# A change to a kernel

A Trainium2 kernel in raw Bass. Each change is traced through the code before it is run; then its result is given, and at the end why.

## The inputs

The reference program's inputs, by name, type and shape:

~~~text
x: float32 [4, 512, 512]
ctx_1024: float32 [4, 512, 256]
L0_attn_wq: float32 [512, 512]
L0_attn_wk: float32 [512, 512]
L0_attn_wv: float32 [512, 512]
L0_attn_wo: float32 [512, 512]
L0_attn_fq1_w: float32 [32, 32]
L0_attn_fq1_b: float32 [32]
L0_attn_fq2_w: float32 [32, 32]
L0_attn_fq2_b: float32 [32]
L0_attn_fk1_w: float32 [32, 32]
L0_attn_fk1_b: float32 [32]
L0_attn_fk2_w: float32 [32, 32]
L0_attn_fk2_b: float32 [32]
L0_attn_norm_w: float32 [32]
L0_xattn_in_proj_w: float32 [512, 256]
L0_xattn_conv_w: float32 [512, 1, 4]
L0_xattn_conv_b: float32 [512]
L0_xattn_x_proj_w: float32 [48, 512]
L0_xattn_dt_proj_w: float32 [512, 16]
L0_xattn_dt_proj_b: float32 [512]
L0_xattn_A_log: float32 [512, 16]
L0_xattn_D: float32 [512]
L0_ffn_gate_w: float32 [2048, 512]
L0_ffn_gate_b: float32 [2048]
L0_ffn_val_w: float32 [2048, 512]
L0_ffn_val_b: float32 [2048]
L0_ffn_out_w: float32 [512, 2048]
L0_ffn_out_b: float32 [512]
~~~

## The kernel

This version passes the check below. Parts that the changes do not touch are left out, as marked.

~~~python
from contextlib import ExitStack
import concourse.bass as bass
from concourse import mybir
fp32 = mybir.dt.float32
bf16 = mybir.dt.bfloat16
fp8 = mybir.dt.float8e4
ALU = mybir.AluOpType
ACT = mybir.ActivationFunctionType
AX = mybir.AxisListType
P = 128
BATCH, L, D = 4, 512, 512
CTX = 256
HEADS, DK = 16, 32
GROUPS = HEADS * DK // P
HPG = P // DK
TT = L // P
KT = D // P
N = 16
RANK = 16
TAPS = 4
# ... lines 21 to 24 left out
WPC = WCH // 3
SCALE = DK ** -0.5
# ... lines 27 to 30 left out
UNITS = 2 * N
TOTAL = BATCH * UNITS
W_IN, W_MISC, W_ATTN = 16 * 9, 16 * 9, 16 * 4
SETUP_V = 15
class Signal:
    def __init__(self, ctx, nc, name, per_row):
        self.sem = ctx.enter_context(nc.semaphore(name))
        self.per_row = per_row
    def at(self, b, n=None):
        return self.sem, b * self.per_row + (self.per_row if n is None else n)
class Banks:
    def __init__(self, ctx, nc, name, count, products):
        self.banks = [ctx.enter_context(nc.psum_tensor(f"{name}{k}", [P, 512], fp32)) for k in range(count)]
        self.full_sem = [ctx.enter_context(nc.semaphore(f"{name}{k}_full")) for k in range(count)]
        self.drained_sem = [ctx.enter_context(nc.semaphore(f"{name}{k}_drained")) for k in range(count)]
        self.place, self.order = {}, [key for key, _ in products]
        used, last = [0] * count, [-1] * count
        for i, (key, allowed) in enumerate(products):
            k = min(allowed, key=lambda k: last[k])
            assert key not in self.place
            self.place[key] = (k, used[k])
            used[k] += 1
            last[k] = i
        self.emitted = 0
    def begin(self, *key):
        assert self.order[self.emitted] == key, (self.order[self.emitted], key)
        self.emitted += 1
    def bank(self, *key):
        return self.banks[self.place[key][0]]
    def full(self, *key):
        return self.full_sem[self.place[key][0]]
    def drained(self, *key):
        return self.drained_sem[self.place[key][0]]
    def free_at(self, *key):
        k, r = self.place[key]
        return self.drained_sem[k], r
    def full_at(self, *key):
        k, r = self.place[key]
        return self.full_sem[k], r + 1
    def drained_at(self, *key):
        k, r = self.place[key]
        return self.drained_sem[k], r + 1
    def all_full_at(self, *keys):
        last = {}
        for key in keys:
            k, r = self.place[key]
            last[k] = max(last.get(k, -1), r)
        return [(self.full_sem[k], r + 1) for k, r in last.items()]
    def all_drained_at(self, *keys):
        last = {}
        for key in keys:
            k, r = self.place[key]
            last[k] = max(last.get(k, -1), r)
        return [(self.drained_sem[k], r + 1) for k, r in last.items()]
def quarters(half):
    return (2 * half, 2 * half + 1)
def front_products(b):
    return [(b, "xin", e) for e in range(KT)] + [(b, "xdbl")]
def attention_products(b):
    out = []
    for g in range(GROUPS):
        out += [(b, m, g) for m in ("q1", "q2", "k1", "k2")]
        if g + 1 < GROUPS:
            out += [(b, "q", g + 1)]
        if g:
            out += [(b, "ms", g - 1)]
        if b + 1 < BATCH and g == 2:
            out += [(b + 1, "dt", 0), (b + 1, "dt", 1)]
        out += [(b, "kfT", g), (b, "S", g, 0), (b, "S", g, 1), (b, "kv", g)]
        if g + 1 < GROUPS:
            out += [(b, "k", g + 1)]
        out += [(b, "o", g), (b, "S", g, 2), (b, "S", g, 3)]
        if g + 1 < GROUPS:
            out += [(b, "v", g + 1)]
        if b == 0 and g == 1:
            out += [(0, "gsum")]
    return out
def ffn_products(f, b):
    out = [(f, "rT")] + [(f, "xqT", k) for k in range(KT)]
    for t in range(TT):
# ... lines 111 to 115 left out
                out += [(f, "hT", t - 1, j) for j in quarters(c - 1)]
        if t:
# ... lines 118 to 136 stand in the diff
        out += on(every, [(f, "yT", t) for t in range(TT)])
        out += on(every, ffn_products(f, b if b < BATCH else None))
        if b < BATCH:
            out += on(every, [(b, "q", 0), (b, "k", 0)])
        out += on(every, [(f, "hT", TT - 1, j) for j in quarters(0)])
        if b + 1 < BATCH:
# ... lines 143 to 149 stand in the diff
    return out
FIRST_POINTS = [("r", i) for i in range(4)] + [("a", g, i) for g in range(GROUPS) for i in range(7)]
LATER_POINTS = ([("r", i) for i in range(8)]
                + [("f", t, i) for t in range(TT) for i in range(2 if t else 3)]
                + [("a", g, i) for g in range(GROUPS) for i in (0, 2, 4, 6)][:-1])
assert len(FIRST_POINTS) == len(LATER_POINTS) == UNITS
# ... lines 156 to 161 stand in the diff
def decoder_layer(nc, x, ctxT, wqT, wkT, wvT, woT, fmaps, fbias, normw, inT, convw, convb, xpT, dtpT, dtb, alog,
                  dskip, wffn, ffbias, outb, ident, ident16, id96, causal, headones, out, parts):
    ctx = ExitStack()
    with ctx:
        def sb(name, shape, dt=fp32):
            return ctx.enter_context(nc.sbuf_tensor(name, shape, dt))
        def signal(name, per_row):
            return Signal(ctx, nc, name, per_row)
        def once(name):
            return ctx.enter_context(nc.semaphore(name))
        WQ, WK, WV, WO = (sb(n, [P, KT, D]) for n in ("WQ", "WK", "WV", "WO"))
# ... lines 173 to 175 left out
        NW = sb("NW", [P, 1])
        WIN = sb("WIN", [P, CTX // P, D])
# ... lines 178 to 189 stand in the diff
        ZROW = sb("ZROW", [32, P], bf16)
        OUTB = sb("OUTB", [P, D])
        IDF = sb("IDF", [P, P])
# ... lines 193 to 203 left out
        ONEC = sb("ONEC", [P, 1])
        XBC = sb("XBC", [2 * N + RANK, L])
# ... lines 206 to 216 stand in the diff
        OT = sb("OT", [P, KT, L])
        ARENA = sb("ARENA", [P, 6144])
        CT = X1[:, 0:CTX // P, :]
        DECAY, decay_before, turn = [], [], 0
        for u in range(TOTAL):
            point = (LATER_POINTS if u >= UNITS else FIRST_POINTS)[u % UNITS]
# ... lines 223 to 237 left out
        KFN = part(3072, 512).rearrange("p (c d) -> p c d", c=TT)
        V = [part(3584 + 512 * i, 512).rearrange("p (c d) -> p c d", c=TT) for i in range(2)]
# ... lines 240 to 245 left out
        Z = part(0, 2048).rearrange("p (t d) -> p t d", t=TT)
        KVB = part(5632, 384).rearrange("p (c d) -> p c d", c=3)
        XQT = part(1024, 1024, bf16).rearrange("p (k t) -> p k t", k=KT)
        G = [part(2048 + 512 * i, 512) for i in range(2)]
        HT = part(3072, 1024, bf16).rearrange("p (k t) -> p k t", k=HK)
# ... lines 251 to 265 left out
        RSTD = sb("RSTD", [P, TT])
# ... lines 267 to 277 left out
        ABS = sb("ABS", [P, WCH])
        ASUM = sb("ASUM", [P, 3])
# ... lines 280 to 287 stand in the diff
        w_attn = once("w_attn")
        bias_parts = once("bias_parts")
# ... lines 290 to 306 left out
        u_ready = signal("u_ready", KT)
# ... lines 308 to 312 left out
        ln_ready = signal("ln_ready", KT)
        sp_step = signal("sp_step", 3 * KT)
# ... lines 315 to 331 stand in the diff
        nmr_step = signal("nmr_step", 1)
        xn_ready = signal("xn_ready", TT)
        kv_step = signal("kv_step", GROUPS)
        kv_ready = signal("kv_ready", GROUPS)
# ... lines 336 to 342 stand in the diff
        rp_step = signal("rp_step", 5)
        h_step = signal("h_step", 6 * TT)
        hr_ready = signal("hr_ready", 2 * TT)
        bias_added = signal("bias_added", 1)
        block = ctx.enter_context(nc.Block())
        @block.sync
        def _(sp):
            def context(b):
                sp.dma_start(CT, ctxT[b].rearrange("(k p) t -> p k t", p=P)).then_inc(ctx_loaded.sem, 16)
            def c_row(u):
# ... lines 353 to 361 stand in the diff
            def load_abs(i):
                if i >= len(ABS_STAGE):
                    sp.wait_ge(abs_done, i - len(ABS_STAGE) + 1)
                sp.dma_start(ABS_STAGE[i % len(ABS_STAGE)], wffn[i]).then_inc(w_abs[i % len(ABS_STAGE)], 16)
            def load_tern(j):
                before = [m for m in range(j) if tern_buffer(m) == tern_buffer(j)]
                if before:
                    sp.wait_ge(tern_done, before[-1] + 1)
                else:
                    sp.wait_ge(abs_done, WCH)
                sp.dma_start(TERN_STAGE[tern_buffer(j)], wffn[j]).then_inc(w_tern[tern_buffer(j)], 16)
            def residual_rows(b):
                if b + 1 < BATCH:
                    sp.wait_ge(*sp_step.at(b + 1, 6))
                else:
                    sp.wait_ge(*R.drained_at(b - 1, "yT", TT - 1))
                sp.dma_start(X1[:, :, :], x[b].rearrange("(t p) d -> p t d", p=P)).then_inc(x_loaded.sem, 16)
            def result_rows(f, t):
                sp.wait_ge(*R.drained_at(f, "O", t))
                sp.dma_start(out[f, t * P:(t + 1) * P, :], X2[:, t, :]).then_inc(out_stored.sem, 16)
            context(0)
# ... lines 383 to 389 stand in the diff
            for dst, src in ((IDF[:, :], ident), (IDB[:, :], ident16), (CAUSAL[:, :], causal),
                             (HONES[:, :], headones), (FM[:, :, :], fmaps),
                             (FB[:, :], fbias), (NW[:, :], normw), (OUTB[:, :], outb.partition_broadcast(P)),
                             (BIAS[:, :], ffbias)):
                sp.dma_start(dst, src).then_inc(w_misc, 16)
            for dst, src in ((WQ, wqT), (WK, wkT), (WV, wvT), (WO, woT)):
                sp.dma_start(dst[:, :, :], src.rearrange("(k p) n -> p k n", p=P)).then_inc(w_attn, 16)
            for i in range(len(ABS_STAGE)):
                load_abs(i)
# ... lines 399 to 408 stand in the diff
            sp.wait_ge(parts_stored, 16 * 3)
            for g in range(2):
# ... lines 411 to 419 stand in the diff
                if j == 15:
                    for m in range(4):
# ... lines 422 to 426 left out
            for b in range(1, BATCH):
                f = b - 1
                sp.wait_ge(*R.full_at(f, "o", GROUPS - 1))
                sp.dma_start(XB, x[b].rearrange("(t p) d -> p t d", p=P)).then_inc(xb_loaded.sem, 16)
                for j in range(UNITS):
                    if j == 10:
                        if b + 1 < BATCH:
                            sp.wait_ge(*R.drained_at(f, "yT", TT - 1))
                            context(b + 1)
                        else:
                            residual_rows(b)
                    if j in (13, 15, 18, 20):
# ... lines 439 to 446 stand in the diff
                result_rows(BATCH - 1, t)
            sp.wait_ge(*out_stored.at(BATCH - 1))
        @block.tensor
        def _(pe):
            def product(key, terms, ready=()):
                R.begin(*key)
                for r in (R.free_at(*key), *ready):
                    pe.wait_ge(*r)
                for n, (o, lhs, rhs, start) in enumerate(terms):
                    last = pe.matmul(o, lhs, rhs, start=start, stop=n == len(terms) - 1)
                last.then_inc(R.full(*key), 1)
            def over_k(o, pairs):
                return [(o, lhs, rhs, n == 0) for n, (lhs, rhs) in enumerate(pairs)]
            def xin(b, e):
                key = (b, "xin", e)
                product(key, over_k(R.bank(*key)[:, :], [(WIN[:, k, e * P:(e + 1) * P], CT[:, k, :])
                                                         for k in range(CTX // P)]),
                        [ctx_loaded.at(b)])
            def xdbl(b):
                key = (b, "xdbl")
                product(key, over_k(R.bank(*key)[0:2 * N + RANK, :], [(WXP[:, k, :], U[:, k, :]) for k in range(KT)]),
# ... lines 468 to 474 stand in the diff
                R.begin(*key)
                for r in (R.free_at(*key), *ready):
                    pe.wait_ge(*r)
                for i in range(KT):
                    last = pe.transpose(o[:, i * P:(i + 1) * P], source(i), IDF[:, :])
                last.then_inc(R.full(*key), 1)
            def normed_T(b, k):
                transposes((b, "xnT", k), lambda t: XB[:, t, k * P:(k + 1) * P], [xn_ready.at(b)])
            def qk(b, name, g):
                w, key = {"q": WQ, "k": WK}[name], (b, name, g)
                product(key, over_k(R.bank(*key)[:, :],
                                    [(w[:, k, g * P:(g + 1) * P], XNT[:, k, :]) for k in range(KT)]),
                        R.all_drained_at(*((b, "xnT", k) for k in range(KT))))
            def v(b, g):
# ... lines 489 to 492 left out
                for t in range(TT):
                    for k in range(KT):
                        last = pe.matmul(o[:, t * P:(t + 1) * P], XNT[:, k, t * P:(t + 1) * P],
                                         WV[:, k, g * P:(g + 1) * P], start=k == 0, stop=k == KT - 1)
                last.then_inc(R.full(*key), 1)
            def feature(b, i, g):
                key = (b, ("q1", "q2", "k1", "k2")[i], g)
                src, of = ((QT, "q"), (KTT, "k"))[i // 2]
                product(key, over_k(R.bank(*key)[:, :], [(FM[:, i, :], src)]), [R.drained_at(b, of, g)])
            def keys_T(b, g):
                transposes((b, "kfT", g), lambda c: KF[:, c * P:(c + 1) * P], [R.drained_at(b, "k2", g)])
            def kv(b, g):
# ... lines 505 to 509 left out
                for c in range(TT - 1):
                    last = pe.matmul(o[:, c * P:(c + 1) * P], KFN[:, c, :], V[(g + 1) % 2][:, c, :], start=True, stop=True)
                last.then_inc(R.full(*key), 1)
            def scores(b, g, h):
# ... lines 514 to 519 left out
                for c in range(TT):
                    last = pe.matmul(o[:, c * P:(c + 1) * P], KF[rows, c * P:(c + 1) * P],
                                     QF[rows, c * P:(c + 1) * P], start=True, stop=True)
                last.then_inc(R.full(*key), 1)
            def attend(b, g, pair):
# ... lines 525 to 536 left out
                for c in range(TT):
                    for h in heads:
                        rows = slice(DK * h, DK * (h + 1))
                        last = pe.matmul(o[rows, c * P:(c + 1) * P], V[(g + 1) % 2][:, c, rows],
                                         ST[h % 2][:, c * P:(c + 1) * P], start=False, stop=True,
                                         skip_group_check=True)
                if pair:
                    last.then_inc(R.full(*key), 1)
            def mean_square(b, g):
                key = (b, "ms", g)
                product(key, over_k(R.bank(*key)[:, :], [(HONES[:, :], OT[:, g, :])]), [sq_ready.at(b, g + 1)])
            def project(b, t):
                key = (b, "wo", t)
                product(key, over_k(R.bank(*key)[:, :],
                                    [(OT[:, k, t * P:(t + 1) * P], WO[:, k, :]) for k in range(KT)]),
                        [R.drained_at(b, "o", GROUPS - 1)])
            def mixer_T(b, t):
                transposes((b, "yT", t), lambda e: Z[:, e, t * P:(t + 1) * P], [yg_ready.at(b)])
            def spread_b(u):
                b, _, n = unit(u)
                if u >= 2:
                    pe.wait_ge(*dbu_done.at(0, u - 1))
                if u % UNITS == 0:
# ... lines 560 to 587 stand in the diff
                R.begin(*key)
                pe.wait_ge(*R.free_at(*key))
                pe.wait_ge(*rp_step.at(f))
                for t in range(TT):
                    last = pe.transpose(o[:, t * P:(t + 1) * P], RP[:, t, :, :].rearrange("p g r -> p (g r)"),
                                        IDB[:, :])
                last.then_inc(R.full(*key), 1)
            def rows_T(f, k):
                transposes((f, "xqT", k), lambda t: OT[:, t, k * P:(k + 1) * P], [xr_ready.at(f)])
            def up(f, t, c):
# ... lines 598 to 601 left out
                for i, m in enumerate(("G", "V")):
# ... lines 603 to 608 left out
                    for k in range(KT):
                        w = W8[:, WPC * i + 2 * k + c // 2, (c % 2) * 512:(c % 2) * 512 + 512]
                        last = pe.matmul(o, XQT[:, k, t * P:(t + 1) * P], w, start=False, stop=k == KT - 1)
                    last.then_inc(R.full(*key), 1)
# ... lines 613 to 615 left out
            def down(f, t):
# ... lines 617 to 621 left out
                pe.matmul(o[:, 0:2], ZROW[:, :], ZROW[:, 0:2], start=True, stop=False,
                          skip_group_check=True)
                for k in range(HK):
                    last = pe.matmul(o, HT[:, k, :], W8[:, 2 * WPC + k // 2, (k % 2) * 512:(k % 2) * 512 + 512],
                                     start=False, stop=k == HK - 1, skip_group_check=True)
                last.then_inc(R.full(*key), 1)
# ... lines 628 to 686 left out
            def step(b, f):
                new = b is not None
                front = new and b + 1 < BATCH
                mean_square(f, GROUPS - 1)
# ... lines 691 to 696 left out
                if new:
                    units(b, "r", 1)
                    units(b, "r", 2)
                    for k in range(KT):
# ... lines 701 to 708 stand in the diff
                units(b, "r", 6)
                scales_T(f)
# ... lines 711 to 745 left out
        def _(act):
            def drain(key, dst, src):
                act.wait_ge(*R.full_at(*key))
                act.activation(dst, src, ACT.Copy).then_inc(R.drained(*key), 1)
            def tap(b, e):
# ... lines 751 to 753 left out
                act.activation(U[:, e, :], R.bank(b, "xin", e)[:, :], ACT.Identity, bias=CB[:, e:e + 1],
                               scale=CW[:, e, TAPS - 1:TAPS]).then_inc(tap_done.sem, 1)
            def silu_u(b, e):
                act.wait_ge(*R.drained_at(b, "xin", e))
                act.activation(U[:, e, :], U[:, e, :], ACT.Silu).then_inc(u_ready.sem, 1)
            def rstd(b, i):
# ... lines 760 to 762 left out
                act.activation(RSTD[:, :], LNV[:, :], ACT.Exp, scale=-0.5).then_inc(ln_rstd[i].sem, 1)
            def step_size(b, e):
# ... lines 765 to 768 left out
                act.activation(ex, R.bank(*key)[:, :], ACT.Abs, bias=DTB[:, e:e + 1]).then_inc(dt_raw.sem, 1)
                act.activation(DT[:, e, :], R.bank(*key)[:, :], ACT.Relu, bias=DTB[:, e:e + 1])\
                   .then_inc(R.drained(*key), 1)
                act.wait_ge(*dt_raw.at(b, e + 1))
                act.activation(ex, ex, ACT.Exp, scale=-1.0).then_inc(ex_ready.sem, 1)
            def logs(b, e):
                if b:
                    act.wait_ge(*dbu_done.at(b - 1, N * (e // 2 + 1)))
                act.wait_ge(*ex_ready.at(b, e + 1))
                act.activation(DU[:, e, :], EXS[e], ACT.Square, bias=SHIFTC[:, :], scale=THIRD_ROOT)\
                   .then_inc(series_ready.sem, 1)
                act.activation(LOGS[e], EXS[e], ACT.Ln, bias=ONEC[:, :]).then_inc(ln_ready.sem, 1)
            def decay(u):
                b, h, n = unit(u)
# ... lines 783 to 785 left out
                elif decay_before[u] is not None:
                    act.wait_ge(*scan_done.at(0, decay_before[u] + 1))
                to = decay_of(u)
                for i in range(2):
# ... lines 790 to 805 stand in the diff
                    return
# ... lines 807 to 816 stand in the diff
                    for m in tern_at(j - 1):
                        ternary(m)
            def values(b, g):
                drain((b, "v", g), V[(g + 1) % 2].rearrange("p c d -> p (c d)"), R.bank(b, "v", g)[:, :])
            def first_factor(b, g, i):
                name, dst = (("q1", T1), ("k1", T2))[i]
                act.wait_ge(*R.full_at(b, name, g))
                act.activation(dst, R.bank(b, name, g)[:, :], ACT.Identity, bias=FB[:, 2:3] if i else FBS[:, :],
                               scale=1.0 if i else SCALE).then_inc(R.drained(b, name, g), 1)
# ... lines 826 to 828 left out
            def rms(b, g):
                key = (b, "ms", g)
                act.wait_ge(*R.full_at(*key))
                act.activation(OT[:, g, :], R.bank(*key)[:, :], ACT.Ln, bias=EPSC[:, :], scale=1.0 / DK)\
                   .then_inc(R.drained(*key), 1)
                act.wait_ge(*R.drained_at(*key))
                act.activation(OT[:, g, :], OT[:, g, :], ACT.Exp, scale=-0.5).then_inc(rms_ready.sem, 1)
            def gate_z(b, t):
                act.wait_ge(*nmr_step.at(b, 1))
                act.activation(Z[:, t, :], X1[:, t, :], ACT.Silu, bias=NMR[:, t:t + 1],
                               scale=RSTD[:, t:t + 1]).then_inc(sz_ready.sem, 1)
# ... lines 840 to 889 left out
            def x_proj(b):
                drain((b, "xdbl"), XBC[:, :], R.bank(b, "xdbl")[0:2 * N + RANK, :])
            def attention(b, f):
# ... lines 893 to 922 left out
                square(b, GROUPS - 1)
            def first_row():
# ... lines 925 to 936 left out
                    step_size(0, e)
                    logs(0, e - 1)
# ... lines 939 to 946 stand in the diff
                units(0, "r", 1)
                values(0, 0)
                units(0, "r", 2)
                for e in range(KT):
                    tap(1, e)
                units(0, "r", 3)
# ... lines 953 to 958 stand in the diff
                new = b is not None
                front = new and b + 1 < BATCH
                rms(f, GROUPS - 1)
                if new:
# ... lines 963 to 965 left out
                    units(b, "r", 1)
                    rstd(b, 0)
# ... lines 968 to 975 stand in the diff
                exp_and_log()
                if new:
                    normed_columns(b)
                units(b, "r", 3)
                units(b, "r", 4)
                units(b, "r", 5)
# ... lines 982 to 988 stand in the diff
                units(b, "r", 7)
                rows_T(f)
                if new:
                    for i in (10, 11, 12):
                        decay(b * UNITS + i)
                    act.preload_act_table_set("silu_and_others")
                for t in range(TT):
# ... lines 996 to 1004 left out
                    if new:
                        round_hidden(f, t)
                        if t == 1:
                            exp_and_log()
                            for i in (13, 14, 15, 16):
                                decay(b * UNITS + i)
# ... lines 1011 to 1016 stand in the diff
                    decay(b * UNITS + 17)
                    decay(b * UNITS + 18)
# ... lines 1019 to 1029 left out
            act.activation(ACOL[:, :, :], ACOL[:, :, :], ACT.Exp).then_inc(setup_a, 1)
            act.wait_ge(setup_v, 5)
            first_row()
            for b in range(1, BATCH):
                step(b, b - 1)
            step(None, BATCH - 1)
        @block.gpsimd
        def _(pool):
            def bias(f):
                pool.wait_ge(*xn2_ready.at(f))
                pool.tensor_tensor(X2[:, :, :], X2[:, :, :], OUTB[:, :].unsqueeze(1).broadcast_to([P, TT, D]),
# ... lines 1041 to 1054 stand in the diff
                    bias(u // UNITS - 1)
            bias(BATCH - 1)
        @block.vector
        def _(dve):
            def setup():
                done = 0
                def step(ins, hold=True):
                    nonlocal done
                    done += 1
                    ins.then_inc(setup_v, 1)
                    if hold:
                        dve.wait_ge(setup_v, done)
                step(dve.memset(EPSC[:, :], EPS), False)
                step(dve.memset(ONEC[:, :], 1.0), False)
                step(dve.memset(MAGICC[:, :], MAGIC), False)
                step(dve.memset(MAGICN[:, :], -MAGIC), False)
                step(dve.memset(SHIFTC[:, :], -0.75 * THIRD_ROOT), False)
                step(dve.memset(ONES, 1.0), False)
                for i in range(len(DEC)):
                    step(dve.memset(DEC[i][:, :, 0:1], 0.0), False)
                step(dve.memset(RP[:, :, :, :], 0.0), False)
                dve.wait_ge(setup_a, 1)
                step(dve.tensor_scalar(ACOL[:, :, :], ACOL[:, :, :], -1.0, None, ALU.mult), False)
                return step
            def split_biases():
                def step(ins):
                    nonlocal done
                    done += 1
                    ins.then_inc(bias_parts, 1)
# ... lines 1084 to 1090 stand in the diff
                step(dve.tensor_tensor(BREST[:, :], BREST[:, :], BPART[:, 1, :], ALU.subtract))
                step(dve.tensor_copy(BPART[:, 2, :], BREST[:, :]))
            def more_setup(step):
                dve.wait_ge(w_misc, W_MISC)
                step(dve.tensor_scalar(FBS[:, :], FB[:, 0:1], SCALE, None, ALU.mult), False)
                dve.wait_ge(w_attn, W_ATTN)
                step(dve.tensor_scalar(WO[:, :, :], WO[:, :, :], NW[:, 0:1], None, ALU.mult), False)
                step(dve.memset(ZROW[:, :], 0.0), False)
# ... lines 1099 to 1107 left out
            def normed(b, i, src, ready):
                dve.wait_ge(*ln_rstd[i].at(b))
                dst = src if i == 0 else OT
                for t in range(TT):
                    dve.tensor_scalar(dst[:, t, :], src[:, t, :], MV[:, t, 0:1], RSTD[:, t:t + 1],
                                      ALU.subtract, ALU.mult).then_inc(ready.sem, 1)
            def conv(b, e):
                dve.wait_ge(*tap_done.at(b, e + 1))
                x_in = R.bank(b, "xin", e)
                for s in range(1, TAPS):
                    if s > 1:
                        dve.wait_ge(*conv_step.at(b, e * (TAPS - 2) + s - 1))
                    ins = dve.scalar_tensor_tensor(U[:, e, s:], x_in[:, 0:L - s], CW[:, e, TAPS - 1 - s:TAPS - s],
                                                   U[:, e, s:], ALU.mult, ALU.add)
                    ins.then_inc(conv_step.sem if s < TAPS - 1 else R.drained(b, "xin", e), 1)
            def split(b):
                bc = BC3[b % 2]
                dve.wait_ge(*R.drained_at(b, "xdbl"))
                dve.tensor_copy(bc[0:32, :], XBC[0:32, :]).then_inc(split_step.sem, 1)
                dve.wait_ge(*split_step.at(b, 1))
                dve.tensor_tensor(BCR, XBC[0:32, :], bc[0:32, :], ALU.subtract).then_inc(split_step.sem, 1)
# ... lines 1129 to 1135 left out
            def softplus(b, e):
                ex, s, lg = EXS[e], DU[:, e, :], LOGS[e]
                dve.wait_ge(*series_ready.at(b, e + 1))
                dve.scalar_tensor_tensor(s, s, 1.0 - 0.75 ** 2 / 3, ex, ALU.add, ALU.mult).then_inc(sp_step.sem, 1)
                dve.wait_ge(*ln_ready.at(b, e + 1))
                dve.scalar_tensor_tensor(lg, ex, SMALL, lg, ALU.is_lt, ALU.add).then_inc(sp_step.sem, 1)
# ... lines 1142 to 1145 left out
                dve.tensor_tensor(DT[:, e, :], DT[:, e, :], s, ALU.add).then_inc(dt_ready.sem, 1)
                dve.wait_ge(*dt_ready.at(b, e + 1))
                dve.tensor_tensor(s, DT[:, e, :], U[:, e, :], ALU.mult).then_inc(du_ready.sem, 1)
            def inputs_b(u):
# ... lines 1150 to 1157 stand in the diff
            def scan(u):
                dve.wait_ge(*dbu_done.at(0, u + 1))
                dve.wait_ge(*da_ready.at(0, u + 1))
                w = flat(W[u % 4])
                dve.tensor_tensor_scan(w, flat(decay_of(u)), w, 0.0, ALU.mult, ALU.add).then_inc(scan_done.sem, 1)
            def units(b, *point):
# ... lines 1164 to 1167 left out
                if u + 1 < TOTAL:
# ... lines 1169 to 1182 left out
            def states(b, g):
# ... lines 1184 to 1188 left out
                dve.tensor_tensor(KVB[:, 1, :], KVB[:, 1, :], KVB[:, 0, :], ALU.add).then_inc(kv_step.sem, 1)
                dve.wait_ge(*kv_step.at(b, g + 1))
                dve.tensor_tensor(KVB[:, 2, :], KVB[:, 2, :], KVB[:, 1, :], ALU.add).then_inc(kv_ready.sem, 1)
# ... lines 1192 to 1201 left out
            def row_scales(f):
# ... lines 1203 to 1210 left out
                dve.tensor_scalar(SXQ[:, :], RIN[:, :], 127.0, None, ALU.mult).then_inc(q_step.sem, 1)
# ... lines 1212 to 1258 left out
            def round_hidden(f, t):
                dve.wait_ge(*h_step.at(f, 6 * (t + 1)))
                for half in range(2):
                    h = hidden_half(t, half)
                    dve.tensor_scalar(h, h, HAM[:, 3, t:t + 1], MAGIC, ALU.mult, ALU.add).then_inc(hr_ready.sem, 1)
            def result(f, t):
# ... lines 1265 to 1267 left out
                dve.scalar_tensor_tensor(X2[:, t, :], R.bank(f, "O", t)[:, :], SHO[:, t:t + 1], X2[:, t, :],
                                         ALU.mult, ALU.add).then_inc(R.drained(f, "O", t), 1)
# ... lines 1270 to 1273 left out
            def ternary_scales():
# ... lines 1275 to 1279 left out
                dve.tensor_scalar(GA127[:, :], GAM[:, :], 1.0 / 127, None, ALU.mult).then_inc(gam_step, 1)
                dve.wait_ge(gam_step, 3)
            def ternary(j):
# ... lines 1283 to 1285 left out
                dve.tensor_scalar(src, src, GAI[:, w:w + 1], MAGIC, ALU.mult, ALU.add).then_inc(tern_step, 1)
                dve.wait_ge(tern_step, 2 * j + 1)
                dve.tensor_scalar(src, src, MAGIC - 1.0, MAGIC + 1.0, ALU.max, ALU.min).then_inc(tern_step, 1)
            def residual(f, t):
# ... lines 1290 to 1292 left out
                dve.tensor_tensor(X1[:, t, :], R.bank(f, "wo", t)[:, :], X1[:, t, :], ALU.add)\
                   .then_inc(R.drained(f, "wo", t), 1)
            def gate_shift(f):
                dve.wait_ge(*ln_rstd[1].at(f))
                dve.scalar_tensor_tensor(NMR[:, :], MV[:, :, 0], -1.0, RSTD[:, :], ALU.mult, ALU.mult)\
# ... lines 1298 to 1305 stand in the diff
                    dve.wait_ge(*out_stored.at(f - 1))
                dve.tensor_tensor(X2[:, t, :], R.bank(f, "yT", t)[:, :], X1[:, t, :], ALU.add)\
# ... lines 1308 to 1313 left out
            def attention(b):
                for g in range(GROUPS):
# ... lines 1316 to 1356 left out
            def step(b, f):
# ... lines 1358 to 1433 left out
def kernel(**inputs):
# ... lines 1435 to 1439 left out
    at = {k[8:]: v for k, v in a.items() if k.startswith("L0_attn_")}
# ... lines 1441 to 1452 left out
    rows = dict(
# ... lines 1454 to 1459 left out
        dtb=columns(mx["dt_proj_b"]), alog=columns(mx["A_log"]), dskip=columns(mx["D"]),
# ... lines 1461 to 1477 left out
~~~

## The check

Each version is built for the chip and then run in the instruction-level simulator with its race detector on. The run must end, and the outputs must be finite and agree with the reference within bounds. A version can fail by a data race, a semaphore race, a deadlock, NaN or inf, wrong values, a read of memory that it has not written, or a refusal by the build. The simulator fills memory that was never written with NaN and refuses most reads of bytes that still belong to an earlier tile. The race detector takes semaphore waits and drains, with what follows from them, as order. Queue order serves between TensorE's matmuls and transposes, except in the row-tile case below; on another engine it does not order a compute instruction's write after an earlier compute instruction's read, whatever the distance. It also counts as data races, when nothing orders them, two engines on one PSUM bank and 32-partition quadrant, reads included; two matmuls from different row tiles of one tiling mode into one bank and quadrant; and two Pool instructions in which different Q7 cores both read or both write the same 16 partitions, the cores being counted from each operand's start partition. A wait on an engine's compute instruction covers its earlier compute instructions. Most reads of SBUF or PSUM bytes last written under another tensor's name are refused, padding included.

## Change 1, to the kernel above

~~~diff
--- before.py
+++ after.py
@@ -118,19 +118,19 @@
             out += [(f, "O", t - 1)]
     return out
 def all_products():
-    every, three, last = (0, 1, 2, 3), (0, 1, 2), (3,)
+    every, five, last = (0, 1, 2, 3, 4, 5), (0, 1, 2, 3, 4), (5,)
     def on(banks, keys):
         return [(key, banks) for key in keys]
     def attention(b):
-        return [(key, last if key[1] == "o" else three) for key in attention_products(b)]
+        return [(key, last if key[1] == "o" else five) for key in attention_products(b)]
     out = on(every, front_products(0) + [(0, "dt", e) for e in range(KT)] + [(0, "xnT", k) for k in range(KT)])
-    out += on(three, [(0, "q", 0), (0, "k", 0), (0, "v", 0)] + front_products(1))
+    out += on(five, [(0, "q", 0), (0, "k", 0), (0, "v", 0)] + front_products(1))
     out += attention(0)
     for b in range(1, BATCH + 1):
         f = b - 1
-        out += on(three, [(f, "ms", GROUPS - 1)])
+        out += on(five, [(f, "ms", GROUPS - 1)])
         if b < BATCH:
-            out += on(three, [(b, "dt", 2), (b, "dt", 3)])
+            out += on(five, [(b, "dt", 2), (b, "dt", 3)])
         out += on(every, [(f, "wo", t) for t in range(TT)])
         if b < BATCH:
             out += on(every, [(b, "xnT", k) for k in range(KT)])
@@ -143,7 +143,7 @@
             out += on(every, [(b + 1, "xdbl")])
         out += on(every, [(f, "hT", TT - 1, j) for j in quarters(1)])
         if b < BATCH:
-            out += on(three, [(b, "v", 0)])
+            out += on(five, [(b, "v", 0)])
         out += on(every, [(f, "O", TT - 1)])
         if b < BATCH:
             out += attention(b)
@@ -156,6 +156,8 @@
 UNIT_AT = [{p: b * UNITS + j for j, p in enumerate(LATER_POINTS if b else FIRST_POINTS)} for b in range(BATCH)]
 def unit_at(b, point):
     return None if b is None else UNIT_AT[b].get(point)
+def accumulator(u):
+    return u // N % 3
 def unit(u):
     b, j = divmod(u, UNITS)
     return b, j // N, j % N
@@ -178,12 +180,12 @@
         CW = sb("CW", [P, KT, TAPS])
         CB = sb("CB", [P, KT])
         WXP = sb("WXP", [P, KT, 2 * N + RANK])
-        WDT = sb("WDT", [2 * N + RANK, D])
         DTB = sb("DTB", [P, KT])
         ACOL = sb("ACOL", [P, KT, N])
         DSK = sb("DSK", [P, KT])
         W8 = sb("W8", [P, WCH, 1024], fp8)
         BROW = sb("BROW", [P, HID], bf16)
+        WDT = BROW[32:32 + RANK, 0:2 * D].bitcast(fp32)
         RP = sb("RP", [P, TT, 2, 64], bf16)
         RT = sb("RT", [P, TT, P], bf16)
         ONES = RT[:, 0:2, :].rearrange("p t r -> p (t r)").bitcast(fp32)
@@ -206,11 +208,11 @@
         DT = sb("DT", [P, KT, L])
         DU = sb("DU", [P, KT, L])
         BC3 = [sb(f"BC3{i}", [96, L], bf16) for i in range(2)]
-        YACC = sb("YACC", [P, KT, L])
+        ACC = [sb(f"ACC{i}", [P, 2, L]) for i in range(3)]
         U = sb("U", [P, KT, L])
         DEC = [sb(f"DEC{i}", [P, 2, L]) for i in range(4)]
         W = [sb(f"W{i}", [P, 2, L]) for i in range(4)]
-        CROW = [sb(f"CROW{i}", [P, L]) for i in range(3)]
+        CROW = [sb(f"CROW{i}", [P, L]) for i in range(2)]
         X1 = sb("X1", [P, TT, D])
         X2 = sb("X2", [P, TT, D])
         XNT = sb("XNT", [P, KT, L])
@@ -280,8 +282,7 @@
         GAM = sb("GAM", [P, 3])
         GAI = sb("GAI", [P, 3])
         GA127 = sb("GA127", [P, 3])
-        R = Banks(ctx, nc, "bank", 4, all_products())
-        Y = [ctx.enter_context(nc.psum_tensor(f"Y{i}", [P, 512], fp32)) for i in range(2)]
+        R = Banks(ctx, nc, "bank", 6, all_products())
         PB = [ctx.enter_context(nc.psum_tensor(f"PB{i}", [P, 512], fp32)) for i in range(2)]
         c_rows = nc.dram_tensor("c_rows", (BATCH, N, L), fp32).ap()
         w_in = once("w_in")
@@ -315,17 +316,16 @@
         dt_ready = signal("dt_ready", KT)
         du_ready = signal("du_ready", KT)
         y_init = signal("y_init", KT)
-        y_copied = signal("y_copied", KT)
         ot_zeroed = signal("ot_zeroed", 1)
         c_stored = signal("c_stored", 16)
-        c_loaded = [signal(f"c_loaded{i}", 0) for i in range(3)]
+        c_loaded = [signal(f"c_loaded{i}", 0) for i in range(2)]
         da_ready = signal("da_ready", UNITS)
         b_bcast = signal("b_bcast", UNITS)
         dbu_done = signal("dbu_done", UNITS)
         scan_done = signal("scan_done", UNITS)
         hc_done = signal("hc_done", UNITS)
         pair_done = signal("pair_done", UNITS // 2)
-        y_summed = signal("y_summed", UNITS // 2)
+        y_summed = signal("y_summed", 16 * (UNITS // 2))
         ln_stats = [signal(f"ln{i}_stats", 2 * TT) for i in range(3)]
         ln_log = [signal(f"ln{i}_log", 1) for i in range(3)]
         ln_rstd = [signal(f"ln{i}_rstd", 1) for i in range(3)]
@@ -336,7 +336,7 @@
         sq_ready = signal("sq_ready", GROUPS)
         rms_ready = signal("rms_ready", GROUPS)
         sz_ready = signal("sz_ready", TT)
-        yg_ready = signal("yg_ready", 1)
+        yg_ready = signal("yg_ready", 2)
         xn2_ready = signal("xn2_ready", TT)
         q_step = signal("q_step", 8)
         xr_ready = signal("xr_ready", 4)
@@ -353,9 +353,9 @@
                 b, _, n = unit(u)
                 if u % UNITS == 0:
                     sp.wait_ge(*c_stored.at(b))
-                if u >= 3:
-                    sp.wait_ge(*hc_done.at(0, u - 2))
-                sp.dma_start(CROW[u % 3][:, :], c_rows[b, n].partition_broadcast(P)).then_inc(c_loaded[u % 3].sem, 16)
+                if u >= 2:
+                    sp.wait_ge(*hc_done.at(0, u - 1))
+                sp.dma_start(CROW[u % 2][:, :], c_rows[b, n].partition_broadcast(P)).then_inc(c_loaded[u % 2].sem, 16)
             def store_c(b):
                 sp.wait_ge(*R.drained_at(b, "xdbl"))
                 sp.dma_start(c_rows[b], XBC[N:2 * N, :]).then_inc(c_stored.sem, 16)
@@ -383,7 +383,7 @@
             for dst, src in ((WIN[:, :, :], inT.rearrange("(k p) n -> p k n", p=P)),
                              (CW[:, :, :], convw), (CB[:, :], convb),
                              (WXP[:, :, :], xpT.rearrange("(k p) n -> p k n", p=P)),
-                             (WDT[2 * N:, :], dtpT), (DTB[:, :], dtb), (ACOL[:, :, :], alog), (DSK[:, :], dskip),
+                             (WDT, dtpT), (DTB[:, :], dtb), (ACOL[:, :, :], alog), (DSK[:, :], dskip),
                              (ID96[:, :], id96)):
                 sp.dma_start(dst, src).then_inc(w_in, 16)
             sp.dma_start(XB, x[0].rearrange("(t p) d -> p t d", p=P)).then_inc(xb_loaded.sem, 16)
@@ -399,10 +399,9 @@
             store_c(0)
             c_row(0)
             c_row(1)
-            c_row(2)
             sp.wait_ge(*sp_step.at(0, 3))
             context(1)
-            sp.wait_ge(bias_parts, 6)
+            sp.wait_ge(bias_parts, 7)
             for j in range(3):
                 sp.dma_start(parts[j].rearrange("g (p n) -> (g p) n", p=64), BPART[:, j, :])\
                   .then_inc(parts_stored, 16)
@@ -411,9 +410,9 @@
                 for i in range(3):
                     sp.dma_start(BROW[64 * g + 3 * i:64 * g + 3 * i + 3, :], parts[:, g, :]).then_inc(brow_loaded, 16)
             for j in range(UNITS):
-                if j + 3 == UNITS:
+                if j + 2 == UNITS:
                     store_c(1)
-                c_row(j + 3)
+                c_row(j + 2)
                 for i in abs_at(j):
                     if i + len(ABS_STAGE) < WCH:
                         load_abs(i + len(ABS_STAGE))
@@ -439,8 +438,8 @@
                         result_rows(f, (13, 15, 18, 20).index(j))
                     if b + 1 < BATCH and j == 24:
                         store_c(b + 1)
-                    if b * UNITS + j + 3 < TOTAL:
-                        c_row(b * UNITS + j + 3)
+                    if b * UNITS + j + 2 < TOTAL:
+                        c_row(b * UNITS + j + 2)
                 if b + 1 < BATCH:
                     residual_rows(b)
             for t in range(TT):
@@ -468,7 +467,7 @@
                         [u_ready.at(b)])
             def step_size(b, e):
                 key = (b, "dt", e)
-                product(key, over_k(R.bank(*key)[:, :], [(WDT[2 * N:, e * P:(e + 1) * P], XBC[2 * N:, :])]),
+                product(key, over_k(R.bank(*key)[:, :], [(WDT[:, e * P:(e + 1) * P], XBC[2 * N:, :])]),
                         [R.drained_at(b, "xdbl")])
             def transposes(key, source, ready):
                 o = R.bank(*key)
@@ -560,28 +559,12 @@
                     pe.wait_ge(*bc_parts.at(b))
                 pe.matmul(PB[u % 2][:, :], ID96[:, n:n + 1].broadcast_to([96, P]), BC3[b % 2][:, :],
                           start=True, stop=True).then_inc(b_bcast.sem, 1)
-            def sum_outputs(pair):
-                b, h, n = unit(2 * pair)
-                pe.wait_ge(*pair_done.at(0, pair + 1))
-                if n == 0 and pair:
-                    pe.wait_ge(*y_copied.at(0, 2 * (2 * pair // N)))
-                for i in range(2):
-                    last = pe.matmul(Y[i][:, :], IDF[:, :], W[(2 * pair + 1) % 4][:, i, :], start=n == 0,
-                                     stop=n == N - 2, skip_group_check=True)
-                last.then_inc(y_summed.sem, 1)
-                if n == 12:
-                    pe.wait_ge(*y_init.at(b))
-                    for i in range(2):
-                        pe.matmul(Y[i][:, :], IDF[:, :], YACC[:, 2 * h + i, :], start=False, stop=False,
-                                  skip_group_check=True)
             def units(b, *point):
                 u = unit_at(b, point)
                 if u is None:
                     return
                 if u + 2 < TOTAL:
                     spread_b(u + 2)
-                if u >= 3 and u % 2:
-                    sum_outputs((u - 3) // 2)
             def scales_T(f):
                 key = (f, "rT")
                 o = R.bank(*key)[:, :].bitcast(bf16)
@@ -701,8 +684,6 @@
                         normed_T(b, k)
                     units(b, "r", 3)
                     units(b, "r", 4)
-                else:
-                    sum_outputs(TOTAL // 2 - 1)
                 for t in range(TT):
                     mixer_T(f, t)
                 units(b, "r", 5)
@@ -790,16 +771,14 @@
                     e = 2 * h + i
                     last = act.activation(to[:, i, 1:], DT[:, e, 1:], ACT.Exp, scale=ACOL[:, e, n:n + 1])
                 last.then_inc(da_ready.sem, 1)
-            def skip_term(b):
-                if b:
+            def skip_term(b, h):
+                act.wait_ge(*u_ready.at(b))
+                if h and b:
                     act.wait_ge(*yg_ready.at(b - 1))
-                for e in range(KT):
-                    act.activation(YACC[:, e, :], U[:, e, :], ACT.Identity, scale=DSK[:, e:e + 1])\
+                for i in range(2):
+                    e = 2 * h + i
+                    act.activation(ACC[(2 * b + h) % 3][:, i, :], U[:, e, :], ACT.Identity, scale=DSK[:, e:e + 1])\
                        .then_inc(y_init.sem, 1)
-            def copy_outputs(b, h):
-                act.wait_ge(*y_summed.at(b, N // 2 * (h + 1)))
-                for i in range(2):
-                    act.activation(YACC[:, 2 * h + i, :], Y[i][:, :], ACT.Copy).then_inc(y_copied.sem, 1)
             def units(b, *point):
                 u = unit_at(b, point)
                 if u is None:
@@ -807,10 +786,6 @@
                 j = u % UNITS
                 if u + 2 < TOTAL:
                     decay(u + 2)
-                if j == 17:
-                    copy_outputs(b, 0)
-                if j == 1 and b:
-                    copy_outputs(b - 1, 1)
                 if b == 0:
                     for i in abs_at(j):
                         abs_sums(i)
@@ -939,8 +914,9 @@
                 logs(0, KT - 1)
                 decay(0)
                 decay(1)
+                skip_term(0, 0)
                 normed_columns(0)
-                skip_term(0)
+                skip_term(0, 1)
                 units(0, "r", 0)
                 act.wait_ge(setup_v, SETUP_V)
                 projections(0)
@@ -953,6 +929,7 @@
                 for e in range(KT):
                     silu_u(1, e)
                 exp_and_log()
+                skip_term(1, 0)
                 x_proj(1)
                 attention(0, None)
             def step(b, f):
@@ -968,8 +945,6 @@
                     for e in (2, 3):
                         logs(b, e)
                     units(b, "r", 2)
-                else:
-                    copy_outputs(f, 1)
                 rstd(f, 1)
                 for t in range(TT):
                     gate_z(f, t)
@@ -982,7 +957,7 @@
                 rstd(f, 2)
                 units(b, "r", 6)
                 if new:
-                    skip_term(b)
+                    skip_term(b, 1)
                 else:
                     act.preload_act_table_set("silu_and_others")
                 round_rows(f)
@@ -1011,6 +986,7 @@
                             act.preload_act_table_set("silu_and_others")
                 if front:
                     silu_u(b + 1, KT - 1)
+                    skip_term(b + 1, 0)
                 if new:
                     projections(b)
                     exp_and_log()
@@ -1041,14 +1017,21 @@
                                    ALU.add).then_inc(bias_added.sem, 1)
             def outputs_c(u):
                 pool.wait_ge(*scan_done.at(0, u + 1))
-                pool.wait_ge(*c_loaded[u % 3].at(0, 16 * (u // 3 + 1)))
+                pool.wait_ge(*c_loaded[u % 2].at(0, 16 * (u // 2 + 1)))
                 w = W[u % 4][:, :, :]
-                pool.tensor_tensor(w, w, CROW[u % 3][:, :].unsqueeze(1).broadcast_to([P, 2, L]), ALU.mult)\
+                pool.tensor_tensor(w, w, CROW[u % 2][:, :].unsqueeze(1).broadcast_to([P, 2, L]), ALU.mult)\
                     .then_inc(hc_done.sem, 1)
                 if u % 2:
+                    b, h, n = unit(u)
                     even = W[(u - 1) % 4][:, :, :]
                     pool.wait_ge(*hc_done.at(0, u + 1))
                     pool.tensor_tensor(w, w, even, ALU.add).then_inc(pair_done.sem, 1)
+                    pool.wait_ge(*pair_done.at(0, u // 2 + 1))
+                    if n == 1:
+                        pool.wait_ge(*y_init.at(b, 2 * h + 2))
+                    if u > 1:
+                        pool.wait_ge(*y_summed.at(0, 16 * (u // 2)))
+                    pool.dma_start(ACC[accumulator(u)][:, :, :], w, accum_op=ALU.add).then_inc(y_summed.sem, 16)
             for u in range(TOTAL):
                 outputs_c(u)
                 if u >= UNITS and u % UNITS == 7:
@@ -1084,7 +1067,8 @@
                     dve.wait_ge(bias_parts, done)
                 done = 0
                 dve.wait_ge(w_misc, W_MISC)
-                step(dve.memset(BROW[:, :], 0.0))
+                for g in range(2):
+                    step(dve.memset(BROW[64 * g:64 * g + 32, :], 0.0))
                 step(dve.tensor_copy(BPART[:, 0, :], BIAS[:, :]))
                 step(dve.tensor_tensor(BREST[:, :], BIAS[:, :], BPART[:, 0, :], ALU.subtract))
                 step(dve.tensor_copy(BPART[:, 1, :], BREST[:, :]))
@@ -1150,8 +1134,10 @@
                 b, h, n = unit(u)
                 dve.wait_ge(*b_bcast.at(0, u + 1))
                 dve.wait_ge(*du_ready.at(b, 2 * h + 2))
-                if u >= 4:
-                    dve.wait_ge(*(y_summed if u % 2 else pair_done).at(0, (u - 4) // 2 + 1))
+                if u >= 4 and u % 2:
+                    dve.wait_ge(*y_summed.at(0, 16 * ((u - 4) // 2 + 1)))
+                elif u >= 4:
+                    dve.wait_ge(*pair_done.at(0, (u - 4) // 2 + 1))
                 dve.tensor_tensor(W[u % 4][:, :, :], DU[:, 2 * h:2 * h + 2, :],
                                   PB[u % 2][:, :].unsqueeze(1).broadcast_to([P, 2, L]), ALU.mult)\
                    .then_inc(dbu_done.sem, 1)
@@ -1298,8 +1284,10 @@
                    .then_inc(nmr_step.sem, 1)
             def gate_mixer(f):
                 dve.wait_ge(*sz_ready.at(f))
-                dve.wait_ge(*y_copied.at(f))
-                dve.tensor_tensor(Z, YACC[:, :, :], Z, ALU.mult).then_inc(yg_ready.sem, 1)
+                dve.wait_ge(*y_summed.at(f))
+                for h in range(2):
+                    dve.tensor_tensor(Z[:, 2 * h:2 * h + 2, :], ACC[(2 * f + h) % 3][:, :, :], Z[:, 2 * h:2 * h + 2, :],
+                                      ALU.mult).then_inc(yg_ready.sem, 1)
             def add_mixer(f, t):
                 dve.wait_ge(*R.full_at(f, "yT", t))
                 if t == 0 and f:
~~~

### Trace

1. Hunks in order.
- `all_products`: R grows from four to six banks; "o" sits alone on bank 5, the rest of attention on 0..4.
- `accumulator(u)`: `u // N % 3`.
- WDT becomes rows 32..47 of BROW, bitcast to fp32.
- YACC becomes ACC, three buffers of [P, 2, L]; CROW goes from 3 to 2.
- Y's two banks go.
- Semaphores: `y_copied` goes, `c_loaded` has two, `y_summed` counts 256 a row, `yg_ready` 2.
- SP: `c_row` runs two ahead instead of three; the WDT load target changes; `bias_parts` wait 6 to 7; `store_c(1)` moves to j = 30.
- PE: `step_size` operand; `sum_outputs` and its waits are removed.
- ACT: `skip_term(b, h)` split and moved; `copy_outputs` removed.
- Pool: waits and an accumulating DMA of each pair into ACC.
- DVE: two 32-row memsets of BROW, the odd-unit wait in `inputs_b`, and `gate_mixer` in halves.

2. Space. PSUM: 6 R banks + 2 PB = 8, the whole of it. SBUF per partition: WDT −2048 bytes, YACC to ACC −8192 + 12288, CROW −2048; the net is 0. Semaphores: four new for two banks, less one `y_copied` and one `c_loaded`, net +2; the full total cannot be formed.

3. Banks. Does a smaller distance or a shared bank arise? Least-recently-used choice over six (or five) banks only lengthens the reuse distance. Each product waits `R.free_at`, and every full or drained count comes from the same `place` table. `begin` still checks the same key order. Bank 5 carries "o" through both `attend` pairs and no `five` product can enter it. After attention the first `every` products are "wo", which already wait `R.drained_at(b, "o", GROUPS - 1)`. Closed.

4. WDT in BROW. The DMA writes partitions 32..47, columns 0..1023 of bf16, which is 512 fp32: [16, 512]. The memsets cover 0..31 and 64..95, and the BROW row loads 0..8 and 64..72. No partition overlaps. The matmul reads `WDT[:, ...]` at partitions 32..47 against `XBC[2 * N:, :]`, also 32..47, as before. The w_in list still has nine entries, so 144 holds. The DVE steps are 2 + 5 = 7 and SP waits 7. Does the bias matmul read BROW rows 32..63 or 96..127? Its lines (603 to 608) are left out, so this cannot be settled; apart from the WDT read, nothing printed reads beyond the memset rows.

5. CROW with two slots. Unit u waits `c_loaded[u % 2]` ≥ 16·(u//2+1): units 0 and 1 need 16, unit 2 needs 32 on slot 0. `c_row(2)` at j = 0 waits hc_done 1, so unit 0 has finished reading slot 0 and its load has been observed complete. Middle: `c_row(34)` waits hc_done 33, unit 32. The last is 127, guarded by `< TOTAL`. `c_row(32)` is issued at j = 30, just after `store_c(1)`, and waits `c_stored.at(1)`. Order holds.

6. Does the shorter lookahead close a cycle through SP? At j, SP still waits for hc_done j+1, as before. New delays fall where SP waits first: j = 10 puts `c_row(12)` behind the yT drains; j = 13 puts `c_row(15)` behind O,0. Unit 15's row is first needed by DVE in `inputs_b(18)`, which waits pair_done 8 (units 14, 15). Unit 17 is ("a", 0, 0), in attention, while O,0 is emitted in t = 1 of the FFN. j = 18 and 20 hold back pairs (20,21) and (22,23), which before were held by the same lines. At row starts, pair (2,3) waited on j = 0 before and waits j = 1 now, with no blocking line between. In row 0, loads issued at even j now precede the rows of pair (j+2, j+3), which `inputs_b(j+6)` needs; the `abs_sums` that the `load_abs` among them await belong to earlier units. DVE's call order is left out, but no printed edge returns.

7. The accumulating DMA. `pool.dma_start(ACC..., w, accum_op=ALU.add)` is fp32 SBUF to SBUF on the Pool queue; the Trainium skill's DMA page ties accumulate to SWDGE, which this is. That page also warns that an accumulate reads its destination and writes it later, so another access in between is lost. Pool waits `y_summed` ≥ 16·(u//2) before issuing: u = 1 none, u = 3 waits 16, u = 127 waits 1008. One transfer is in flight at a time, so 16·k can be met only by the first k transfers. The source is ready: `pair_done` ≥ u//2+1 is waited first.

8. Reuse of W. Odd slot: `inputs_b(5)` overwrites W[1], waits 16·((5−4)//2+1) = 16, the DMA of units 0 and 1. Unit 127 waits 16·62, which is pair 61, units 122 and 123, whose DMA read W[3]. Even slot: `inputs_b(4)` waits pair_done 1, the Pool add that read W[0]. Both close.

9. ACC's three turns. `(2b + h) % 3` equals `u // 16 % 3`. For n = 1 Pool waits y_init b·4+2h+2; ACT issues (0,0), (0,1), (1,0), then (1,1), (2,0) and so on, so the counts match. Suspicion: (2,0) writes ACC[1], last used by (0,1), and `if h and b` gives it no wait. It stands in step(1), after `skip_term(1, 1)` waited `yg_ready.at(0)` = 2, both halves of `gate_mixer(0)`. Likewise (3,0) writes ACC[0], used by (1,1), after (2,1) waited 4. (1,1) writes ACC[0], used by (0,0), and waits 2 directly. Closed.

10. Stalls on y_init. Unit 32b+17 needs (b,1), issued just after r6, before unit 17. Unit 32b+1 needs (b,0), issued in the previous step's front part; in row 0 it precedes r0. `skip_term(b, 1)` waits for `gate_mixer(b-1)`, whose own `y_summed` wait needs the previous row's pairs only. No cycle.

11. U. `skip_term` now waits `u_ready.at(b)`. In the front part it follows `silu_u(b + 1, KT - 1)`, so the count is reachable. The half (b,1) stands where the whole skip stood, ahead of the next `tap`s; `tap`'s own wait is left out, but y_init still totals 4 a row.

12. Waits lost with `sum_outputs`. PE used to learn of Pool's progress, hence of CROW and c_stored. `x_proj(1)` rewrites XBC, which `store_c(0)` reads by DMA, and its body waits only for xdbl. Does order survive? SP's `c_row(0)` waits `c_stored.at(0)` before `context(1)`; PE's `xin` waits `ctx_loaded.at(1)` and precedes xdbl(1). Later rows pass through `context(b + 1)` likewise. DVE progress still reaches PE by `dbu_done` in `spread_b`. DVE still learns of PE through b_bcast. Closed.

13. `gate_mixer`: `y_summed.at(f)` = 256(f+1), all 16 pairs. It multiplies ACC[(2f+h)%3] into Z columns 2h..2h+1, the same [P, 2, 512] shapes; `mixer_T` waits 2(f+1). The old order after ACT's copies is still covered by sz_ready. Sums are fp32 throughout with the skip term as the start value.

14. No printed line gives a failure. The riskiest new access is the read-modify-write of ACC, closed by `pool.wait_ge(*y_summed.at(0, 16 * (u // 2)))` together with the y_init wait; next is the unwaited `skip_term(b, 0)`, closed by the earlier yg_ready wait. What remains is the unseen number of BROW rows in the bias matmul, and a hidden ordering. A pass is forecast.

Verdict before the run: it passes the check (chance of passing: 80 in 100).

### Result

The version passed the check. It also gave the right result on a Trainium2 chip.

## Why change 1 passed

A near version failed with a data race:

~~~text
RaceCondition: Single-core race (core 0)
READ(U) without proper synchronization with prior op WRITE(U) which is Activation instruction #66, but this READ is only synchronized with Activation instructions through #64.
Prior Instruction I-4736 : ACT Activation wait:S[bank4_drained]>=3 out=[dt.float32@U_set:[[2048, 128], [1, 512]]] in=[dt.float32@U_set:[[2048, 128], [1, 512]], 0, 1, 0] func=ActivationFunctionType.Silu  update:S[u_ready]++1
Current Instruction I-4744 : ACT Activation out=[dt.float32@ACC2_set:[[1024, 128], [1, 512]]] in=[dt.float32@U_set:[[2048, 128], [1, 512]], 0, dt.float32@DSK_set:[[4, 128], [1, 1]], 0] func=ActivationFunctionType.Identity  update:S[y_init]++1
~~~

From that version to this one:

~~~diff
--- before.py
+++ after.py
@@ -773,4 +773,5 @@
                 last.then_inc(da_ready.sem, 1)
             def skip_term(b, h):
+                act.wait_ge(*u_ready.at(b))
                 if h and b:
                     act.wait_ge(*yg_ready.at(b - 1))
~~~

The easiest break was the moved skip term. `skip_term(1, 0)` now stands in `first_row` straight after the four `silu_u(1, e)` and `exp_and_log()`, ahead of `x_proj(1)`. It reads `U`, which those Silu activations have just written on the same ACT queue. `act.wait_ge(*u_ready.at(b))` orders the read: for b = 1 it waits for 8, all four increments of both rows.

The near version differs only by lacking that line. Its message names a write of `U` by Silu (I-4736, `u_ready`) and a read of `U` into `ACC2` (I-4744, `y_init`). ACC index 2 first belongs to `skip_term(1, 0)`. The bank placement gives `(1, "xin", 0)` bank 4's third use, matching `bank4_drained>=3`, so the write is `silu_u(1, 0)`.

The rule, from the message, is that ACT's queue does not make its own earlier write visible to a later read. The old skip of row 0 stood after `step_size`, whose products descend from `xdbl`, which waits `u_ready`.

The other new risk, the accumulate into `ACC`, is closed by the `y_summed` and `y_init` waits on Pool; the DMA page supplies that need. The near version on a chip: not run.

The trace in hindsight. Steps 7 to 9 carried the forecast: they close the accumulate, the `W` slots and the three ACC turns, and their numbers recount correctly. Step 11 met the deciding wait but tested only whether "the count is reachable", not the same-queue read of `U` that it orders; step 14 left that out of its risks.

Step 10 is false in "issued in the previous step's front part": for row 1 `skip_term(1, 0)` stands in `first_row`, the near version's place. Its "issued just after r6" fails for row 0, where `skip_term(0, 1)` precedes `units(0, "r", 0)`. Step 6's list of new delays leaves out j = 15, which now puts unit 17's row behind O,1 where before it put unit 18's. In row 0 only row j+3 of the pair follows the loads of an even j, since `c_row(j + 2)` stands before them. The pass shows no deadlock from either.

Steps 4, 6 and 11 left doubts on omitted lines (the bias matmul's rows, DVE call order, `tap`'s wait); the simulator pass settles them there.

To carry over. When an activation is moved nearer to the ACT instructions that write its input, check for a semaphore wait on those writes; here the old place inherited that order from a PE product and the new place did not.
